# # Reordering of the opening phase: first scores started before the low half of q is ready, second half-group of transposes moved to another PSUM bank, queues of three engines rearranged to match

A Trainium2 kernel in raw Bass, reviewed for correctness before it was run.

## The reference

~~~python
import numpy as np
import jax
import jax.numpy as jnp
def _softmax(x, axis=-1):
    return jax.nn.softmax(x, axis=axis)
def _gelu(x):
    return jax.nn.gelu(x, approximate=True)
def _silu(x):
    return jax.nn.silu(x)
def _sigmoid(x):
    return jax.nn.sigmoid(x)
def _layernorm(x, axis=-1, eps=1e-05):
    m = jnp.mean(x, axis=axis, keepdims=True)
    v = jnp.var(x, axis=axis, keepdims=True)
    return (x - m) / jnp.sqrt(v + eps)
def _scatter_add(tgt, idx, src, axis=0):
    return tgt.at[idx].add(src)
def _segment_sum(src, seg, n):
    return jax.ops.segment_sum(src, seg, n)
kernel_name = 'mk_adj_preln_d1_adj_r2_1bc152'
def setup_inputs(seed: int=0):
    np.random.seed(seed)
    _w = jnp.asarray
    def _rec_inputs():
        import jax
        import jax.numpy as jnp
        _gk = jax.random.key(seed)
        x = -0.0002928 + 1 * jax.random.normal(jax.random.fold_in(_gk, 1), (4096, 256), jnp.float32)
        _w = (1.0 + jnp.arange(4096, dtype=jnp.float32)) ** (-0.5)
        _w = _w / _w.mean()
        _pij = jnp.clip(0.00195312 * _w[:, None] * _w[None, :], 0.0, 1.0)
        _a = jax.random.uniform(jax.random.fold_in(_gk, 2), (4096, 4096)) < _pij
        _a = jnp.logical_or(_a, jnp.swapaxes(_a, -1, -2))
        _a = jnp.logical_or(_a, jnp.eye(4096, dtype=bool))
        _af = _a.astype(jnp.float32)
        _af = _af * jax.random.uniform(jax.random.fold_in(_gk, 3), (4096, 4096), jnp.float32, 0.05, 5.41998)
        adj = _af
        return (x, adj)
    x, adj = _rec_inputs()
    def _L0_gnn_setup():
        import jax, jax.numpy as jnp
        import numpy as np
        N = 4096
        D = 256
        key = jax.random.key(seed)
        ks = jax.random.split(key, 6)
        s = 1.0 / np.sqrt(D)
        return {'x': jax.random.normal(ks[0], (N, D), jnp.float32), 'spatial_encoding': jax.random.normal(ks[1], (N, N), jnp.float32), 'edge_encoding': jax.random.normal(ks[2], (N, N), jnp.float32), 'Wq': jax.random.normal(ks[3], (D, D), jnp.float32) * s, 'bq': jnp.zeros((D,), jnp.float32), 'Wk': jax.random.normal(ks[4], (D, D), jnp.float32) * s, 'bk': jnp.zeros((D,), jnp.float32), 'Wv': jax.random.normal(ks[5], (D, D), jnp.float32) * s, 'bv': jnp.zeros((D,), jnp.float32)}
    _L0_gnn_all = _L0_gnn_setup()
    _L0_gnn_in = {k: v for k, v in _L0_gnn_all.items() if k in ('Wq', 'bq', 'Wk', 'bk', 'Wv', 'bv')}
    del _L0_gnn_all
    return {'x': x, 'adj': adj, 'L0_gnn_Wq': _L0_gnn_in['Wq'], 'L0_gnn_bq': _L0_gnn_in['bq'], 'L0_gnn_Wk': _L0_gnn_in['Wk'], 'L0_gnn_bk': _L0_gnn_in['bk'], 'L0_gnn_Wv': _L0_gnn_in['Wv'], 'L0_gnn_bv': _L0_gnn_in['bv']}
def reference(x, adj, L0_gnn_Wq, L0_gnn_bq, L0_gnn_Wk, L0_gnn_bk, L0_gnn_Wv, L0_gnn_bv):
    import jax
    import jax.numpy as jnp
    def _L0_gnn_ref(x, spatial_encoding, edge_encoding, Wq, bq, Wk, bk, Wv, bv):
        import jax, jax.numpy as jnp
        import numpy as np
        N = 4096
        D = 256
        q = x @ Wq.T + bq
        k = x @ Wk.T + bk
        v = x @ Wv.T + bv
        scale = 1.0 / jnp.sqrt(jnp.asarray(q.shape[-1], q.dtype))
        a = q @ k.T * scale + spatial_encoding + edge_encoding
        attn = jax.nn.softmax(a, axis=-1)
        return attn @ v
    h = jnp.maximum(_layernorm(x, axis=-1), 0.0)
    x = x + _L0_gnn_ref(h, adj, adj, L0_gnn_Wq, L0_gnn_bq, L0_gnn_Wk, L0_gnn_bk, L0_gnn_Wv, L0_gnn_bv)
    return x
_drawn_inputs = setup_inputs
def setup_inputs(seed=0):
    import zlib
    import numpy as np
    out = dict(_drawn_inputs(seed))
    spreads = {'L0_gnn_bq': (0.0, 0.71), 'L0_gnn_bk': (0.0, 0.8), 'L0_gnn_bv': (0.0, 0.1)}
    factors = {}
    for name, (base, spread) in spreads.items():
        noise = np.random.default_rng([zlib.crc32(name.encode()), seed]).standard_normal(out[name].shape)
        drawn = base * np.exp(spread * noise) if base else spread * noise
        out[name] = jnp.asarray(drawn.astype(out[name].dtype))
    for name, factor in factors.items():
        out[name] = (out[name] * factor).astype(out[name].dtype)
    return out
~~~

## The kernel before

This version passed the check below.

~~~python
import concourse.bass as bass
from concourse import mybir
from contextlib import ExitStack
def graph_attention_kernel(nc, x_groups, adj_units, w_pack, b_pack, bv, out):
    f32 = mybir.dt.float32
    f32r = mybir.dt.float32r
    ALU = mybir.AluOpType
    ACT = mybir.ActivationFunctionType
    AX = mybir.AxisListType
    P = 128
    D = 256
    DB = D // P
    GROUPS, _, GT, _ = x_groups.shape
    TILES = GROUPS * GT
    BLOCKS, UNITS = adj_units.shape[0], adj_units.shape[1]
    QB = adj_units.shape[4]
    QS = QB // P
    KT = adj_units.shape[3]
    BANK = KT * QB
    STEPS = BLOCKS * UNITS
    LAG = UNITS + 6
    HOLD = (STEPS - 5, STEPS - 2)
    WARM = 9
    BRIDGE = 1
    Q1_GROUP = GROUPS - 1
    SPLIT_PARTS = 4
    PARTS = GROUPS + 1
    XB = 3
    RING = 23
    PB = 3
    FIRST = UNITS
    EPS = 1e-5
    QSCALE = 0.5 * float(D) ** -0.5
    VW = D + 2
    WC = D + VW
    WB = DB * WC + DB * D
    EARLY_GROUPS = 5
    TURNED = (0, BLOCKS - 1)
    MAXES = (1, 1, 2, 4, 6, 9, 12, 2 * GROUPS - 1)
    term_spill = [nc.dram_tensor(f"term_spill{n}", [TILES, P], f32, kind="Internal").ap() for n in range(2)]
    ctx = ExitStack()
    with ctx:
        def sb(name, shape, dt=f32, within=ctx):
            return within.enter_context(nc.sbuf_tensor(name, shape, dt))
        def sem(name):
            return ctx.enter_context(nc.semaphore(name))
        hT = sb("hT", [P, 2, DB, TILES * P], f32r)
        v = sb("v", [P, TILES, D + VW], f32r)
        qhl = sb("qhl", [P, 2, 2, DB, QB], f32r)
        G = sb("G", [P, 2, DB, D], f32r)
        ident = sb("ident", [P, P])
        bv_rows = sb("bv_rows", [P, D])
        acc = sb("acc", [P, BANK])
        row_max = sb("row_max", [P, QS])
        row_shift = sb("row_shift", [P, QS])
        max_rows = sb("max_rows", [P, QS, P])
        m_row = sb("m_row", [P, QB])
        term_row = sb("term_row", [P, QB])
        row_terms = sb("row_terms", [P, 2, TILES])
        terms_turned = sb("terms_turned", [P, 2, TILES])
        primed = sb("primed", [P, 4])
        query_bias = sb("query_bias", [P, DB])
        term_bias = sb("term_bias", [P, 1])
        inv_sum = sb("inv_sum", [P, QS])
        ring_a = sb("ring_a", [P, FIRST, BANK])
        with ExitStack() as early:
            wqk = sb("wqk", [P, 2, DB, WC], f32r, early)
            w_all = sb("w_all", [P, WB], f32, early)
        with ExitStack() as later:
            x_third = sb("x_third", [P, GT, D], f32, later)
            sb("between", [P, 3, BANK], f32, later)
            v_full = sb("v_full", [P, 2, 2, D], f32, later)
        ring_b = sb("ring_b", [P, RING - FIRST, BANK])
        sb("early_end", [P, 2 * 2 * DB + 2 * DB])
        with ExitStack() as prelude:
            x_pair = sb("x_pair", [P, 2, GT, D], f32, prelude)
            wv_T = sb("wv_T", [P, 2, DB, VW], f32r, prelude)
            stats = sb("stats", [P, GT, 6], f32, prelude)
            mean_var = sb("mean_var", [P, XB, GT, 2], f32, prelude)
            var_eps = sb("var_eps", [P, GT], f32, prelude)
            minus_mean = sb("minus_mean", [P, GT], f32, prelude)
            minus_half = sb("minus_half", [P, GT], f32, prelude)
            rstd = sb("rstd", [P, XB, GT], f32, prelude)
            offset = sb("offset", [P, XB, GT], f32, prelude)
            bias_cols = sb("bias_cols", [P, DB], f32, prelude)
            ones = sb("ones", [P, P], f32, prelude)
            bias_products = sb("bias_products", [P, DB], f32, prelude)
            bias_sum = sb("bias_sum", [P, 1], f32, prelude)
        p_hi = sb("p_hi", [P, PB, KT, QB], f32r)
        p_lo = sb("p_lo", [P, PB, KT, QB], f32r)
        x_res = sb("x_res", [P, QS, D])
        ps = ctx.enter_context(nc.psum_tensor("ps", [P, 8, BANK], f32))
        S_BANK, E_BANK, O_BANK, A_BANK, X_BANK = 0, 2, 4, 6, 7
        HT_BANK, V_BANKS = 2, (4, 6)
        wqk_nat = w_all[:, 0:DB * WC].rearrange("p (o i) -> p o i", o=DB)
        wv_nat = w_all[:, DB * WC:WB].rearrange("p (i o) -> p i o", i=DB)
        bk_col = wqk_nat[:, :, 2 * D]
        def slot(s):
            n = s % RING
            return ring_a[:, n, :] if n < FIRST else ring_b[:, n - FIRST, :]
        def slot_tiles(s):
            return slot(s).rearrange("p (k q) -> p k q", k=KT)
        def rows(g):
            return x_third[:, :, :] if g % XB == 2 else x_pair[:, g % XB]
        def part_of(p):
            if p < 2:
                return 0, range(p * GT // 2, (p + 1) * GT // 2)
            return p - 1, range(GT)
        def by_vector(p):
            return 3 if p == 2 else GT // 2
        def v_bank(g, pair):
            return V_BANKS[0 if g == GROUPS - 1 else pair]
        def o_bank(b):
            return S_BANK if b == BLOCKS - 1 else O_BANK
        def q_at(b, ob):
            return ps[:, S_BANK, 0:QB] if (b, ob) == (0, 1) else ps[:, X_BANK, ob * QB:(ob + 1) * QB]
        def early_terms(b):
            return QS * b < GT * EARLY_GROUPS
        def over_pe(b):
            return sum(t < b for t in TURNED)
        def due(s):
            return None if s in HOLD else s - LAG - sum(h < s for h in HOLD)
        def bank_tiles(n):
            return ps[:, n, :].rearrange("p (k q) -> p k q", k=KT)
        s_w = [sem(f"wq_wk_chunk_loaded{o}") for o in range(DB)]
        s_wv = sem("wv_biases_loaded")
        s_bv = sem("bv_loaded")
        s_bc = sem("bias_columns_loaded")
        s_x0 = [sem(f"x_tile_loaded{j}") for j in range(GT)]
        s_x = [sem(f"x_rows_loaded{b}") for b in range(XB)]
        s_adj = [sem(f"adj_loaded{n}") for n in range(RING)]
        s_xr = sem("x_res_loaded")
        s_out = sem("out_stored")
        s_ones = sem("ones_made")
        s_zero = sem("ident_zeroed")
        s_ident = sem("ident_made")
        s_const = sem("constants_made")
        s_nhi = sem("wq_wk_hi_written")
        s_nlo = sem("wq_wk_lo_written")
        s_whi = sem("wv_hi_written")
        s_wlo = sem("wv_lo_written")
        s_bb = sem("bias_products_ready")
        s_bsum = sem("bias_products_added")
        s_g = sem("G_done")
        s_ghi = sem("G_hi_written")
        s_glo = sem("G_lo_written")
        s_bmm = sem("wk_bq_done")
        s_qb = sem("query_bias_written")
        s_bqk = sem("bq_bk_done")
        s_term = sem("term_bias_written")
        s_uhi = sem("wq_bk_hi_written")
        s_ulo = sem("wq_bk_lo_written")
        s_stat = sem("bn_stats_done")
        s_mv = sem("mean_var_ready")
        s_ve = sem("var_eps_ready")
        s_rstd = sem("rstd_ready")
        s_mm = sem("minus_mean_ready")
        s_off = sem("offset_ready")
        s_norm = sem("x_normalized")
        s_norm2 = sem("two_x_tiles_normalized")
        s_vfull = sem("v_copied")
        s_ht = sem("h_transposed")
        s_hhi = sem("h_hi_written")
        s_hlo = sem("h_lo_written")
        s_vmm = sem("v_projected")
        s_vhi = sem("v_hi_written")
        s_vlo = sem("v_lo_written")
        s_qmm = sem("q_projected")
        s_qhi = sem("q_hi_written")
        s_qlo = sem("q_lo_written")
        s_score = sem("scores_done")
        s_add = sem("logits_written")
        s_kept = sem("first_block_max_kept")
        s_acc = sem("running_max_written")
        s_cols = sem("key_halves_joined")
        s_tz = sem("row_terms_zeroed")
        s_tturn = sem("row_terms_turned")
        s_tst = [sem(f"row_terms_spilled{n}") for n in range(2)]
        s_tin = sem("term_row_loaded")
        s_prime = sem("all_reduce_primed")
        s_max = sem("max_over_partitions")
        s_mt = sem("term_row_added")
        s_mrow = sem("term_row_taken_off")
        s_turn = sem("max_turned")
        s_red = sem("row_max_reduced")
        s_shift = sem("row_max_shifted")
        s_rows = sem("row_max_spread")
        s_bcast = sem("row_max_broadcast")
        s_m = sem("row_max_in_rows")
        s_sub = sem("max_subtracted")
        s_exp = sem("exp_written")
        s_phi = sem("p_hi_written")
        s_plo = sem("p_lo_written")
        s_pv = sem("pv_done")
        s_inv = sem("inv_sum_ready")
        s_xb = sem("x_res_biased")
        s_fin = sem("result_ready")
        s_half = sem("first_query_tile_done")
        s_last = sem("first_query_tile_ready")
        block = ctx.enter_context(nc.Block())
        @block.sync
        def _(sp):
            def load_adj(s):
                if s >= RING:
                    sp.wait_ge(s_exp, s - RING + 1)
                sp.dma_start(slot(s), adj_units[s // UNITS, s % UNITS].rearrange("p k q -> p (k q)"))\
                    .then_inc(s_adj[s % RING], 16)
            def load_x(g):
                if g == 2:
                    sp.wait_ge(s_g, 1)
                if g >= XB:
                    sp.wait_ge(s_ht, DB * (g - XB + 2))
                sp.dma_start(rows(g), x_groups[g]).then_inc(s_x[g % XB], 16)
            def spill_terms(n):
                sp.wait_ge(s_tturn, n + 1)
                for c in range(P // 32):
                    sp.dma_start(term_spill[n][:, 32 * c:32 * c + 32], terms_turned[32 * c:32 * c + 32, n])\
                        .then_inc(s_tst[n], 16)
            def load_terms(b):
                n = 0 if early_terms(b) else 1
                sp.wait_ge(s_tst[n], 16 * (P // 32))
                if b - over_pe(b) > 0:
                    sp.wait_ge(s_mrow, b - over_pe(b))
                sp.dma_start(term_row[:, :], bass.AP(term_spill[n].tensor, b * QB, [[0, P], [1, QB]])).then_inc(s_tin, 16)
            def load_x_res(b):
                if b > 0:
                    sp.wait_ge(s_out, 16 * b)
                sp.dma_start(x_res[:, :, :], x_groups[b * QS // GT, :, b * QS % GT:b * QS % GT + QS])\
                    .then_inc(s_xr, 16)
            def store(b):
                sp.wait_ge(s_fin, b + 1)
                sp.dma_start(out[b], x_res[:, :, :]).then_inc(s_out, 16)
            for j in range(GT):
                if j == GT // 2:
                    sp.wait_ge(s_x0[0], 16)
                sp.dma_start(rows(0)[:, j], x_groups[0, :, j]).then_inc(s_x0[j], 16)
            load_x(1)
            sp.dma_start(bv_rows[:, :], bass.AP(bv.tensor, 0, [[0, P], [1, D]])).then_inc(s_bv, 16)
            for s in range(2):
                load_adj(s)
            for g in range(2, GROUPS):
                load_x(g)
                load_adj(2 * g - 2)
                load_adj(2 * g - 1)
            for s in range(2 * GROUPS - 2, FIRST):
                load_adj(s)
            sp.wait_ge(s_glo, 1)
            sp.wait_ge(s_bmm, 1)
            sp.wait_ge(s_ht, DB * (GROUPS - 1))
            for s in range(FIRST, RING - 2):
                load_adj(s)
            spill_terms(0)
            sp.wait_ge(s_vlo, 2 * GROUPS)
            for s in range(RING - 2, RING):
                load_adj(s)
            for s in range(RING, STEPS + UNITS):
                if s < STEPS:
                    load_adj(s)
                b, u = (s - RING) // UNITS, (s - RING) % UNITS
                if b >= 1 and u == 2:
                    store(b - 1)
                if u == 1 and b + 1 < BLOCKS and b + 1 not in TURNED:
                    load_terms(b + 1)
                if s == RING + 2:
                    spill_terms(1)
                if u == 4:
                    if b == 0:
                        sp.wait_ge(s_vmm, TILES // 2)
                    load_x_res(b)
            for i in range(QS):
                sp.wait_ge((s_last, s_fin)[i], (1, BLOCKS)[i])
                sp.dma_start(out[BLOCKS - 1, :, i], x_res[:, i]).then_inc(s_out, 16)
            sp.wait_ge(s_out, 16 * (BLOCKS - 1 + QS))
        @block.gpsimd
        def _(pool):
            nc.gpsimd.memset(ones[:, :], 1.0).then_inc(s_ones, 1)
            nc.gpsimd.memset(ident[:, :], 0.0).then_inc(s_zero, 1)
            pool.wait_ge(s_zero, 1)
            nc.gpsimd.affine_select(out=ident[:, :], in_=ident[:, :], compare_op=ALU.not_equal, fill=1.0,
                                    base=0, pattern=[[-1, P]], channel_multiplier=1).then_inc(s_ident, 1)
            nc.gpsimd.memset(minus_half[:, :], -0.5)
            nc.gpsimd.memset(row_terms[:, :, :], 0.0).then_inc(s_tz, 1)
            nc.gpsimd.memset(v[:, :, D:VW].bitcast(f32), 1.0).then_inc(s_const, 1)
            pool.wait_ge(s_const, 1)
            def make_rstd(p):
                g, tiles = part_of(p)
                at = slice(tiles[0], tiles[-1] + 1)
                pool.wait_ge(s_ve, p + 1)
                nc.gpsimd.tensor_tensor(rstd[:, g % XB, at], var_eps[:, at], minus_half[:, at], ALU.pow)\
                    .then_inc(s_rstd, 1)
                if p == 0:
                    return
                if p > 1:
                    pool.wait_ge(s_off, p - 1)
                nc.gpsimd.tensor_scalar(minus_mean[:, at], mean_var[:, g % XB, at, 0], -1.0, 0.0, ALU.mult, ALU.add)\
                    .then_inc(s_mm, 1)
                pool.wait_ge(s_mm, p)
                pool.wait_ge(s_rstd, p + 1)
                nc.gpsimd.tensor_tensor(offset[:, g % XB, at], minus_mean[:, at], rstd[:, g % XB, at], ALU.mult)\
                    .then_inc(s_off, 1)
            def v_lo(g, pair):
                pool.wait_ge(s_vhi, 2 * g + pair + 1)
                t = GT * g + 2 * pair
                nc.gpsimd.tensor_tensor(v[:, t:t + 2, VW:VW + D], v_full[:, pair], v[:, t:t + 2, 0:D].bitcast(f32),
                                        ALU.subtract).then_inc(s_vlo, 1)
            make_rstd(0)
            pool.wait_ge(s_bc, 16)
            for ob in range(DB):
                pool.wait_ge(s_w[ob], 16)
            nc.gpsimd.tensor_tensor(bias_products[:, :], bias_cols[:, :], bk_col, ALU.mult).then_inc(s_bb, 1)
            pool.wait_ge(s_bb, 1)
            nc.gpsimd.tensor_tensor(bias_sum[:, :], bias_products[:, 0:1], bias_products[:, 1:2], ALU.add)\
                .then_inc(s_bsum, 1)
            pool.wait_ge(s_whi, 1)
            pool.wait_ge(s_norm2, 1)
            nc.gpsimd.tensor_tensor(wv_T[:, 1, :, 0:D], wv_nat, wv_T[:, 0, :, 0:D].bitcast(f32), ALU.subtract)\
                .then_inc(s_wlo, 1)
            for p in range(1, XB):
                make_rstd(p)
            for g in range(GROUPS):
                v_lo(g, 0)
                if g == 0:
                    make_rstd(XB)
                v_lo(g, 1)
                if g + XB < GROUPS:
                    make_rstd(g + XB + 1)
            def maximum(b):
                n = b - over_pe(b) + 1
                if n == 1:
                    nc.gpsimd.partition_all_reduce(primed[:, :], ident[:, 0:4], P, bass.bass_isa.ReduceOp.max)\
                        .then_inc(s_prime, 1)
                pool.wait_ge(s_cols, b + 1)
                pool.wait_ge(s_sub, UNITS * b)
                nc.gpsimd.partition_all_reduce(m_row[:, :], max_rows.ap().rearrange("p i n -> p (i n)"), P,
                                               bass.bass_isa.ReduceOp.max).then_inc(s_max, 1)
                pool.wait_ge(s_max, n)
                pool.wait_ge(s_tin, 16 * n)
                nc.gpsimd.tensor_tensor(m_row[:, :], m_row[:, :], term_row[:, :], ALU.add).then_inc(s_mt, 1)
                pool.wait_ge(s_mt, n)
                nc.gpsimd.tensor_tensor(m_row[:, :], m_row[:, :], term_row[:, :], ALU.subtract).then_inc(s_mrow, 1)
                pool.wait_ge(s_mrow, n)
            pool.wait_ge(s_bv, 16)
            for w in range(STEPS):
                b, u = w // UNITS, w % UNITS
                if u == 0 and b in TURNED:
                    pool.wait_ge(s_m, over_pe(b) + 1)
                elif u == 0:
                    maximum(b)
                m = m_row[:, :].rearrange("p (one q) -> p one q", one=1).broadcast_to([P, KT, QB])
                nc.gpsimd.tensor_tensor(slot_tiles(w), slot_tiles(w), m, ALU.subtract).then_inc(s_sub, 1)
                if u == UNITS - 4:
                    pool.wait_ge(s_xr, 16 * (b + 1))
                    at = bv_rows[:, :].rearrange("p (one d) -> p one d", one=1).broadcast_to([P, QS, D])
                    nc.gpsimd.tensor_tensor(x_res[:, :, :], x_res[:, :, :], at, ALU.add).then_inc(s_xb, 1)
        @block.tensor
        def _(pe):
            def keep_warm(n):
                for _ in range(n):
                    nc.tensor.matmul(ps[:, X_BANK, 0:P], ones[:, :], ones[:, :], start=True, stop=True)
            pe.wait_ge(s_ones, 1)
            keep_warm(WARM)
            def transpose_h(p):
                g, tiles = part_of(p)
                if p != 1 and p < SPLIT_PARTS:
                    pe.wait_ge(s_norm2, max(p, 1))
                if p > 0:
                    pe.wait_ge(s_norm, p)
                    pe.wait_ge(s_hlo, p)
                for ib in range(DB):
                    for j in tiles:
                        last = nc.tensor.transpose(ps[:, HT_BANK + ib, j * P:(j + 1) * P],
                                                   rows(g)[:, j, ib * P:(ib + 1) * P], ident[:, :])
                    last.then_inc(s_ht, 1)
            def split_product(dst, lhs, rhs):
                n = 0
                for ib in range(DB):
                    for a, c in ((0, 0), (1, 0), (0, 1)):
                        last = nc.tensor.matmul(dst, lhs(a, ib), rhs(c, ib), start=(n == 0), stop=(n == 3 * DB - 1))
                        n += 1
                return last
            def multiply_weights():
                def product(ob, a, c):
                    for m in range(DB):
                        last = nc.tensor.matmul(ps[:, V_BANKS[0] + m, 0:VW], wqk[:, a, ob, m * P:(m + 1) * P],
                                                wqk[:, c, ob, D:WC], start=(a + c + ob == 0),
                                                stop=(a == 1 and ob == DB - 1))
                    return last
                pe.wait_ge(s_nhi, 1)
                product(0, 0, 0)
                keep_warm(BRIDGE)
                pe.wait_ge(s_nhi, 2)
                product(1, 0, 0)
                for ob in range(DB):
                    pe.wait_ge(s_nlo, ob + 1)
                    product(ob, 0, 1)
                    last = product(ob, 1, 0)
                last.then_inc(s_g, 1)
            def multiply_query_bias():
                pe.wait_ge(s_bc, 16)
                for m in range(DB):
                    for ob in range(DB):
                        last = nc.tensor.matmul(ps[:, S_BANK + 1, m:m + 1], wqk_nat[:, ob, D + m * P:D + (m + 1) * P],
                                                bias_cols[:, ob:ob + 1], start=(ob == 0), stop=(ob == DB - 1))
                last.then_inc(s_bmm, 1)
            def multiply_bias_pair():
                pe.wait_ge(s_bsum, 1)
                nc.tensor.matmul(ps[:, V_BANKS[1], 0:1], ones[:, :], bias_sum[:, :], start=True, stop=True)\
                    .then_inc(s_bqk, 1)
            def project_q(b):
                if b == 2:
                    pe.wait_ge(s_m, 1)
                for ob in range(DB):
                    last = split_product(ps[:, X_BANK, ob * QB:(ob + 1) * QB],
                                         lambda a, ib: G[:, a, ib, ob * P:(ob + 1) * P],
                                         lambda a, ib: hT[:, a, ib, b * QB:(b + 1) * QB])
                last.then_inc(s_qmm, 1)
            def project_first_q():
                for a, c in ((0, 0), (1, 0), (0, 1)):
                    if c == 1:
                        multiply_bias_pair()
                    pe.wait_ge((s_hhi, s_glo, s_hlo)[a + 2 * c], 1)
                    for ob in range(DB):
                        for ib in range(DB):
                            last = nc.tensor.matmul(q_at(0, ob), G[:, a, ib, ob * P:(ob + 1) * P], hT[:, c, ib, 0:QB],
                                                    start=(a + c + ib == 0), stop=(c == 1 and ib == DB - 1))
                last.then_inc(s_qmm, 1)
            def project_v(g, pair):
                if g > 0:
                    pe.wait_ge(s_vhi, 2 * g + pair if v_bank(g, pair) != V_BANKS[pair] else 2 * (g - 1) + pair + 1)
                for n in range(2):
                    t = GT * g + 2 * pair + n
                    last = split_product(ps[:, v_bank(g, pair) + n, 0:VW],
                                         lambda a, ib: hT[:, a, ib, t * P:(t + 1) * P],
                                         lambda c, ib: wv_T[:, c, ib, :])
                last.then_inc(s_vmm, 1)
            def scores(s):
                b, u = s // UNITS, s % UNITS
                if u == 0:
                    pe.wait_ge(s_qlo, b + 1)
                if s >= 2:
                    pe.wait_ge(s_add, s - 1)
                for k in range(KT):
                    at = (KT * u + k) * P
                    last = split_product(ps[:, S_BANK + s % 2, k * QB:(k + 1) * QB],
                                         lambda a, ib: hT[:, a, ib, at:at + P],
                                         lambda c, ib: qhl[:, b % 2, c, ib, :])
                last.then_inc(s_score, 1)
            def turn_max(b):
                pe.wait_ge(s_cols, b + 1)
                if b == 0:
                    pe.wait_ge(s_vhi, 2 * GROUPS - 2)
                if b + 1 < BLOCKS:
                    pe.wait_ge(s_qlo, b + 2)
                for i in range(QS):
                    last = nc.tensor.transpose(ps[:, X_BANK, i * P:(i + 1) * P], max_rows[:, i, :],
                                               ident[:, :])
                last.then_inc(s_turn, 1)
            def spread_max(b):
                pe.wait_ge(s_rows, over_pe(b) + 1)
                for i in range(QS):
                    last = nc.tensor.transpose(ps[:, X_BANK, i * P:(i + 1) * P], max_rows[:, i, :], ident[:, :])
                last.then_inc(s_bcast, 1)
            def weigh_values(w):
                b, u = w // UNITS, w % UNITS
                if w == 0:
                    pe.wait_ge(s_vlo, 2 * GROUPS)
                if u == 0 and b == BLOCKS - 1:
                    pe.wait_ge(s_add, STEPS)
                elif u == 0 and b > 0:
                    pe.wait_ge(s_fin, b)
                pe.wait_ge(s_plo, w + 1)
                for i in range(QS):
                    for k in range(KT):
                        n = KT * u + k
                        hi = p_hi[:, w % PB, k, i * P:(i + 1) * P]
                        lo = p_lo[:, w % PB, k, i * P:(i + 1) * P]
                        at = o_bank(b) + i
                        nc.tensor.matmul(ps[:, at, 0:VW], hi, v[:, n, 0:VW], start=(n == 0), stop=False)
                        nc.tensor.matmul(ps[:, at, 0:VW], lo, v[:, n, 0:VW], start=False, stop=False)
                        last = nc.tensor.matmul(ps[:, at, 0:D], hi, v[:, n, VW:VW + D], start=False,
                                                stop=(n == TILES - 1))
                    if w == STEPS - 1 and i == 0:
                        last.then_inc(s_half, 1)
                last.then_inc(s_pv, 1)
            multiply_weights()
            pe.wait_ge(s_ident, 1)
            transpose_h(0)
            multiply_query_bias()
            project_first_q()
            pe.wait_ge(s_wlo, 1)
            pe.wait_ge(s_ulo, 1)
            project_v(0, 0)
            transpose_h(1)
            scores(0)
            transpose_h(2)
            pe.wait_ge(s_term, 1)
            project_v(0, 1)
            scores(1)
            for g in range(1, GROUPS):
                pe.wait_ge(s_hlo, g + 2)
                project_v(g, 0)
                if g + 1 < GROUPS:
                    transpose_h(g + 2)
                if g == Q1_GROUP:
                    pe.wait_ge(s_vhi, 2 * g)
                    project_q(1)
                scores(2 * g)
                if g + 1 < GROUPS:
                    project_v(g, 1)
                    scores(2 * g + 1)
            scores(FIRST - 1)
            for s in range(FIRST, STEPS + LAG + len(HOLD)):
                b, u = s // UNITS, s % UNITS
                if s < STEPS:
                    scores(s)
                if s == FIRST:
                    project_v(GROUPS - 1, 1)
                if s == FIRST:
                    turn_max(0)
                if s == FIRST + 1:
                    spread_max(0)
                if u == UNITS // 2 and b + 1 < BLOCKS:
                    project_q(b + 1)
                if s not in HOLD and due(s) >= 0:
                    weigh_values(due(s))
                if s == STEPS:
                    turn_max(BLOCKS - 1)
                if s == STEPS + 1:
                    spread_max(BLOCKS - 1)
        @block.scalar
        def _(act):
            for ob in range(DB):
                nc.scalar.dma_start(w_all[:, ob * WC:(ob + 1) * WC], w_pack[:, ob * WC:(ob + 1) * WC])\
                    .then_inc(s_w[ob], 16)
            nc.scalar.dma_start(w_all[:, DB * WC:], w_pack[:, DB * WC:WB]).then_inc(s_wv, 16)
            nc.scalar.dma_start(bias_cols[:, :], b_pack).then_inc(s_bc, 16)
            for ob in range(DB):
                act.wait_ge(s_w[ob], 16)
                nc.scalar.copy(wqk[:, 0, ob], wqk_nat[:, ob]).then_inc(s_nhi, 1)
            def h_hi(p):
                g, tiles = part_of(p)
                act.wait_ge(s_ht, DB * p + DB)
                nc.scalar.activation(hT[:, 0, :, (g * GT + tiles[0]) * P:(g * GT + tiles[-1] + 1) * P],
                                     ps[:, HT_BANK:HT_BANK + DB, tiles[0] * P:(tiles[-1] + 1) * P],
                                     ACT.Relu).then_inc(s_hhi, 1)
            def normalize(p):
                g, tiles = part_of(p)
                if 1 < p < SPLIT_PARTS:
                    tiles = tiles[by_vector(p):]
                act.wait_ge(s_off, p)
                for j in tiles:
                    last = nc.scalar.activation(rows(g)[:, j], rows(g)[:, j], ACT.Identity,
                                                bias=offset[:, g % XB, j:j + 1], scale=rstd[:, g % XB, j:j + 1])
                last.then_inc(s_norm, 1)
            def q_hi(b):
                act.wait_ge(s_qmm, b + 1)
                if b >= 2:
                    act.wait_ge(s_score, UNITS * (b - 1))
                for ob in range(DB):
                    nc.scalar.activation(qhl[:, b % 2, 0, ob, :], q_at(b, ob), ACT.Identity,
                                         bias=query_bias[:, ob:ob + 1]).then_inc(s_qhi, 1)
            def v_hi(g, pair):
                act.wait_ge(s_vmm, 2 * g + pair + 1)
                if g > 0:
                    act.wait_ge(s_vlo, 2 * (g - 1) + pair + 1)
                t = GT * g + 2 * pair
                if t == 0:
                    act.wait_ge(s_tz, 1)
                at = ps[:, v_bank(g, pair):v_bank(g, pair) + 2, :]
                nc.scalar.copy(v_full[:, pair], at[:, :, 0:D])
                nc.scalar.copy(v[:, t:t + 2, 0:D], at[:, :, 0:D])
                nc.scalar.activation(row_terms[:, 0 if g < EARLY_GROUPS else 1, t:t + 2], at[:, :, D], ACT.Identity, bias=term_bias[:, :],
                                     scale=QSCALE).then_inc(s_vhi, 1)
            act.wait_ge(s_wv, 16)
            nc.scalar.copy(wv_T[:, 0, :, 0:D], wv_nat).then_inc(s_whi, 1)
            act.wait_ge(s_g, 1)
            nc.scalar.mul(G[:, 0], ps[:, V_BANKS[0]:V_BANKS[0] + DB, 0:D], QSCALE).then_inc(s_ghi, 1)
            h_hi(0)
            act.wait_ge(s_glo, 1)
            nc.scalar.copy(wv_T[:, 0, :, D:VW], ps[:, V_BANKS[0]:V_BANKS[0] + DB, D:VW]).then_inc(s_uhi, 1)
            act.wait_ge(s_bmm, 1)
            nc.scalar.mul(query_bias[:, :], ps[:, S_BANK + 1, 0:DB], QSCALE).then_inc(s_qb, 1)
            act.wait_ge(s_qb, 1)
            normalize(1)
            q_hi(0)
            act.wait_ge(s_bqk, 1)
            nc.scalar.mul(term_bias[:, :], ps[:, V_BANKS[1], 0:1], QSCALE).then_inc(s_term, 1)
            h_hi(1)
            normalize(2)
            act.wait_ge(s_wlo, 1)
            act.wait_ge(s_term, 1)
            v_hi(0, 0)
            h_hi(2)
            v_hi(0, 1)
            normalize(3)
            for g in range(1, GROUPS):
                v_hi(g, 0)
                if g + 1 < GROUPS:
                    h_hi(g + 2)
                if g == Q1_GROUP:
                    q_hi(1)
                if g + 2 < GROUPS:
                    normalize(g + 3)
                v_hi(g, 1)
            def exponential(w):
                act.wait_ge(s_sub, w + 1)
                if w >= 2:
                    act.wait_ge(s_plo, w - 1)
                nc.scalar.activation(ps[:, E_BANK + w % 2, :], slot(w), ACT.Exp, scale=2.0).then_inc(s_exp, 1)
            def write_p_hi(w):
                act.wait_ge(s_exp, w + 1)
                if w >= PB:
                    act.wait_ge(s_pv, w - PB + 1)
                nc.scalar.copy(p_hi[:, w % PB], bank_tiles(E_BANK + w % 2)).then_inc(s_phi, 1)
            def keep_max(b):
                act.wait_ge(s_bcast, over_pe(b) + 1)
                if b > 0:
                    act.wait_ge(s_sub, UNITS * b)
                nc.scalar.copy(m_row[:, :], ps[:, X_BANK, 0:QB]).then_inc(s_m, 1)
            for s in range(FIRST, STEPS + LAG + len(HOLD)):
                b, u = s // UNITS, s % UNITS
                if s not in HOLD and 0 <= due(s) + 1 < STEPS:
                    write_p_hi(due(s) + 1)
                if s in (FIRST + 1, STEPS + 2):
                    keep_max(b - 1)
                if s not in HOLD and 0 <= due(s) + 2 < STEPS:
                    exponential(due(s) + 2)
                if u == UNITS // 2 and b + 1 < BLOCKS:
                    q_hi(b + 1)
        @block.vector
        def _(dve):
            def tile_stats(g, j):
                if g == 0:
                    dve.wait_ge(s_x0[j], 16)
                elif j == 0:
                    dve.wait_ge(s_mv, g + 1)
                    dve.wait_ge(s_x[g % XB], 16 * (g // XB + (1 if g % XB else 0)))
                nc.vector.bn_stats(stats[:, j], rows(g)[:, j]).then_inc(s_stat, 1)
            def part_stats(p):
                g, tiles = part_of(p)
                dve.wait_ge(s_stat, GT * g + tiles[-1] + 1)
                for j in tiles:
                    last = nc.vector.bn_aggr(mean_var[:, g % XB, j], stats[:, j])
                last.then_inc(s_mv, 1)
                dve.wait_ge(s_mv, p + 1)
                if p > 0:
                    dve.wait_ge(s_rstd, p)
                at = slice(tiles[0], tiles[-1] + 1)
                nc.vector.tensor_scalar(var_eps[:, at], mean_var[:, g % XB, at, 1], EPS, 1.0, ALU.add, ALU.mult)\
                    .then_inc(s_ve, 1)
            def normalize(p):
                g, tiles = part_of(p)
                dve.wait_ge(s_rstd, p + 1)
                for j in tiles[:by_vector(p)]:
                    last = nc.vector.tensor_scalar(rows(g)[:, j], rows(g)[:, j], mean_var[:, g % XB, j, 0:1],
                                                   rstd[:, g % XB, j:j + 1], ALU.subtract, ALU.mult)
                last.then_inc(s_norm2, 1)
            def h_lo(p):
                g, tiles = part_of(p)
                dve.wait_ge(s_hhi, p + 1)
                hi, lo = (hT[:, a, :, (g * GT + tiles[0]) * P:(g * GT + tiles[-1] + 1) * P] for a in range(2))
                nc.vector.scalar_tensor_tensor(lo, ps[:, HT_BANK:HT_BANK + DB, tiles[0] * P:(tiles[-1] + 1) * P], 0.0,
                                               hi.bitcast(f32), ALU.max, ALU.subtract).then_inc(s_hlo, 1)
            def q_lo(b):
                dve.wait_ge(s_qhi, DB * b + DB)
                for ob in range(DB):
                    last = nc.vector.scalar_tensor_tensor(qhl[:, b % 2, 1, ob, :], q_at(b, ob),
                                                          query_bias[:, ob:ob + 1], qhl[:, b % 2, 0, ob, :].bitcast(f32),
                                                          ALU.add, ALU.subtract)
                last.then_inc(s_qlo, 1)
            def add_adj(s):
                dve.wait_ge(s_score, s + 1)
                dve.wait_ge(s_adj[s % RING], 16 * (s // RING + 1))
                nc.vector.tensor_tensor(slot(s), ps[:, S_BANK + s % 2, :], slot(s), ALU.add).then_inc(s_add, 1)
            def running_max(s):
                b, u = s // UNITS, s % UNITS
                if u == 0:
                    return
                dve.wait_ge(s_add, s + 1)
                kept = acc[:, :] if b == 0 else ps[:, A_BANK, :]
                first = slot(s - 1) if u == 1 else kept
                to = acc[:, :] if u == UNITS - 1 else kept
                if b == 0 and u > 1:
                    dve.wait_ge(s_kept, u - 1)
                last = nc.vector.tensor_tensor(to, first, slot(s), ALU.max)
                if b == 0 and u < UNITS - 1:
                    last.then_inc(s_kept, 1)
                if u == UNITS - 1:
                    last.then_inc(s_acc, 1)
                    dve.wait_ge(s_acc, b + 1)
                    if b == 1:
                        dve.wait_ge(s_bcast, 1)
                    elif b > 1:
                        dve.wait_ge(s_max, b - over_pe(b))
                    halves = acc[:, :].rearrange("p (k i n) -> p k i n", k=KT, i=QS)
                    nc.vector.tensor_tensor(max_rows[:, :, :], halves[:, 0], halves[:, 1], ALU.max)\
                        .then_inc(s_cols, 1)
            def reduce_max(b):
                n = over_pe(b) + 1
                dve.wait_ge(s_turn, n)
                nc.vector.tensor_reduce(out=row_max[:, :], in_=ps[:, X_BANK, 0:QB].rearrange("p (i k) -> p i k", i=QS),
                                        axis=AX.X, op=ALU.max).then_inc(s_red, 1)
                term = row_terms[:, 0 if early_terms(b) else 1, QS * b:QS * b + QS]
                dve.wait_ge(s_red, n)
                nc.vector.tensor_tensor(row_shift[:, :], row_max[:, :], term, ALU.add).then_inc(s_shift, 1)
                dve.wait_ge(s_shift, n)
                wide = [a.rearrange("p (i one) -> p i one", one=1).broadcast_to([P, QS, P])
                        for a in (row_shift[:, :], term)]
                nc.vector.tensor_tensor(max_rows[:, :, :], wide[0], wide[1], ALU.subtract).then_inc(s_rows, 1)
            def turn_terms(n, groups):
                dve.wait_ge(s_vhi, 2 * groups)
                nc.vector.transpose(terms_turned[:, n], row_terms[:, n]).then_inc(s_tturn, 1)
            def write_p_lo(w):
                dve.wait_ge(s_phi, w + 1)
                nc.vector.tensor_tensor(p_lo[:, w % PB], bank_tiles(E_BANK + w % 2), p_hi[:, w % PB].bitcast(f32),
                                        ALU.subtract).then_inc(s_plo, 1)
            def finish(b):
                dve.wait_ge(s_pv, UNITS * (b + 1))
                nc.vector.reciprocal(inv_sum[:, :], ps[:, O_BANK:O_BANK + QS, D]).then_inc(s_inv, 1)
                dve.wait_ge(s_inv, b + 1)
                dve.wait_ge(s_xb, b + 1)
                for i in range(QS):
                    last = nc.vector.scalar_tensor_tensor(x_res[:, i], ps[:, O_BANK + i, 0:D], inv_sum[:, i:i + 1],
                                                          x_res[:, i], ALU.mult, ALU.add)
                last.then_inc(s_fin, 1)
            def finish_last():
                dve.wait_ge(s_xb, BLOCKS)
                for i in range(QS):
                    dve.wait_ge((s_half, s_pv)[i], (1, STEPS)[i])
                    at = o_bank(BLOCKS - 1) + i
                    nc.vector.reciprocal(inv_sum[:, i:i + 1], ps[:, at, D:D + 1]).then_inc(s_inv, 1)
                    dve.wait_ge(s_inv, BLOCKS + i)
                    nc.vector.scalar_tensor_tensor(x_res[:, i], ps[:, at, 0:D], inv_sum[:, i:i + 1], x_res[:, i],
                                                   ALU.mult, ALU.add).then_inc((s_last, s_fin)[i], 1)
            for j in range(GT // 2):
                tile_stats(0, j)
            part_stats(0)
            for ob in range(DB):
                dve.wait_ge(s_nhi, ob + 1)
                nc.vector.tensor_tensor(wqk[:, 1, ob], wqk_nat[:, ob], wqk[:, 0, ob].bitcast(f32),
                                        ALU.subtract).then_inc(s_nlo, 1)
            normalize(0)
            for j in range(GT // 2, GT):
                tile_stats(0, j)
            dve.wait_ge(s_ghi, 1)
            nc.vector.scalar_tensor_tensor(G[:, 1], ps[:, V_BANKS[0]:V_BANKS[0] + DB, 0:D], QSCALE,
                                           G[:, 0].bitcast(f32), ALU.mult, ALU.subtract).then_inc(s_glo, 1)
            part_stats(1)
            h_lo(0)
            dve.wait_ge(s_uhi, 1)
            nc.vector.tensor_tensor(wv_T[:, 1, :, D:VW], ps[:, V_BANKS[0]:V_BANKS[0] + DB, D:VW],
                                    wv_T[:, 0, :, D:VW].bitcast(f32), ALU.subtract).then_inc(s_ulo, 1)
            for j in range(GT):
                tile_stats(1, j)
            part_stats(2)
            q_lo(0)
            normalize(2)
            h_lo(1)
            for j in range(GT):
                tile_stats(2, j)
            part_stats(3)
            h_lo(2)
            normalize(3)
            add_adj(0)
            for j in range(GT):
                tile_stats(3, j)
            part_stats(4)
            for g in range(1, GROUPS):
                add_adj(2 * g - 1)
                if g == 1:
                    h_lo(g + 2)
                if g + XB < GROUPS:
                    for j in range(GT):
                        tile_stats(g + XB, j)
                    part_stats(g + XB + 1)
                if 1 < g < GROUPS - 1:
                    h_lo(g + 2)
                first, behind = MAXES[g - 1], MAXES[g]
                for s in range(first, (first + behind) // 2):
                    running_max(s)
                if g == Q1_GROUP:
                    q_lo(1)
                add_adj(2 * g)
                for s in range((first + behind) // 2, behind):
                    running_max(s)
                if g == EARLY_GROUPS:
                    turn_terms(0, EARLY_GROUPS)
            add_adj(FIRST - 1)
            for s in range(FIRST, STEPS + LAG + len(HOLD) + 1):
                b, u = s // UNITS, s % UNITS
                if s not in HOLD and 0 < due(s) < STEPS and due(s) % UNITS == 0:
                    finish(due(s) // UNITS - 1)
                if s - 1 < STEPS:
                    running_max(s - 1)
                if u == 1 and b - 1 in TURNED:
                    reduce_max(b - 1)
                if s == FIRST + 3:
                    turn_terms(1, GROUPS)
                if s not in HOLD and 0 <= due(s) + 1 < STEPS:
                    write_p_lo(due(s) + 1)
                if s < STEPS:
                    add_adj(s)
                if u == UNITS // 2 and b + 1 < BLOCKS:
                    q_lo(b + 1)
            finish_last()
def kernel(**inputs):
    import numpy as np
    import concourse.bacc as bacc
    from concourse.bass_utils import run_bass_kernel_spmd
    P, QB, KT, GT = 128, 256, 2, 4
    x = np.asarray(inputs["x"])
    adj = np.asarray(inputs["adj"])
    n, d = x.shape
    wq, wk, wv = (np.asarray(inputs[f"L0_gnn_W{c}"]) for c in "qkv")
    bq, bk, bv = (np.asarray(inputs[f"L0_gnn_b{c}"]) for c in "qkv")
    def halves(a):
        return a.reshape(d // P, P, -1).transpose(1, 0, 2).reshape(P, -1)
    def columns(a):
        return a.reshape(d // P, P).T
    pad = np.zeros((P, d // P, 2), np.float32)
    pad[:, :, 0] = columns(bk)
    chunks = [halves(wq).reshape(P, -1, d), halves(wk).reshape(P, -1, d), pad]
    arrays = {
        "in_x": np.ascontiguousarray(x.reshape(-1, GT, P, d).transpose(0, 2, 1, 3)),
        "in_adj": np.ascontiguousarray(
            adj.reshape(n // QB, QB, n // (KT * P), KT, P).transpose(0, 2, 4, 3, 1)),
        "in_w": np.ascontiguousarray(np.concatenate(
            [np.concatenate(chunks, axis=2).reshape(P, -1), halves(wv.T)], axis=1)),
        "in_b": np.ascontiguousarray(columns(bq)),
        "in_bv": np.ascontiguousarray(bv),
    }
    nc = bacc.Bacc("TRN2", target_bir_lowering=False, num_devices=1)
    args = [nc.dram_tensor(k, a.shape, mybir.dt.from_np(a.dtype), kind="ExternalInput").ap()
            for k, a in arrays.items()]
    out = nc.dram_tensor("out", [n // QB, P, QB // P, d], mybir.dt.float32, kind="ExternalOutput").ap()
    graph_attention_kernel(nc, *args, out)
    result = run_bass_kernel_spmd(nc, [arrays], core_ids=[0])
    return result.results[0]["out"].transpose(0, 2, 1, 3).reshape(n, d)
~~~

## The change

The change shortens the start-up of the attention kernel by keeping TensorE busy while q's low half and the next normalized rows are still being made. The first score unit starts on q's high half alone. It places the transposes of x tiles 2 and 3 in the middle of its accumulation, and finishes once q's low half has arrived. To allow this, those transposes move into bank 6, q's second half and the query-bias product swap banks 0 and 1, and the ScalarE and GpSimd queues are reordered so that each result is made in the order in which it is needed.

~~~diff
--- before.py
+++ after.py
@@ -109,12 +109,17 @@
         def by_vector(p):
             return 3 if p == 2 else GT // 2
         def v_bank(g, pair):
             return V_BANKS[0 if g == GROUPS - 1 else pair]
+        def ht_banks(p, at):
+            if p == 1:
+                halves = ps[:, V_BANKS[1], :].rearrange("p (b n) -> p b n", b=DB)
+                return halves[:, :, at.start - GT // 2 * P:at.stop - GT // 2 * P]
+            return ps[:, HT_BANK:HT_BANK + DB, at]
         def o_bank(b):
             return S_BANK if b == BLOCKS - 1 else O_BANK
         def q_at(b, ob):
-            return ps[:, S_BANK, 0:QB] if (b, ob) == (0, 1) else ps[:, X_BANK, ob * QB:(ob + 1) * QB]
+            return ps[:, S_BANK + 1, 0:QB] if (b, ob) == (0, 1) else ps[:, X_BANK, ob * QB:(ob + 1) * QB]
         def early_terms(b):
             return QS * b < GT * EARLY_GROUPS
         def over_pe(b):
             return sum(t < b for t in TURNED)
@@ -317,11 +322,11 @@
                 .then_inc(s_wlo, 1)
             for p in range(1, XB):
                 make_rstd(p)
             for g in range(GROUPS):
-                v_lo(g, 0)
                 if g == 0:
                     make_rstd(XB)
+                v_lo(g, 0)
                 v_lo(g, 1)
                 if g + XB < GROUPS:
                     make_rstd(g + XB + 1)
             def maximum(b):
@@ -364,12 +369,13 @@
                 if p != 1 and p < SPLIT_PARTS:
                     pe.wait_ge(s_norm2, max(p, 1))
                 if p > 0:
                     pe.wait_ge(s_norm, p)
-                    pe.wait_ge(s_hlo, p)
+                if p > 1:
+                    pe.wait_ge(s_hlo, 1 if p == 2 else p)
                 for ib in range(DB):
                     for j in tiles:
-                        last = nc.tensor.transpose(ps[:, HT_BANK + ib, j * P:(j + 1) * P],
+                        last = nc.tensor.transpose(ht_banks(p, slice(j * P, (j + 1) * P))[:, ib],
                                                    rows(g)[:, j, ib * P:(ib + 1) * P], ident[:, :])
                     last.then_inc(s_ht, 1)
             def split_product(dst, lhs, rhs):
                 n = 0
@@ -398,9 +404,9 @@
             def multiply_query_bias():
                 pe.wait_ge(s_bc, 16)
                 for m in range(DB):
                     for ob in range(DB):
-                        last = nc.tensor.matmul(ps[:, S_BANK + 1, m:m + 1], wqk_nat[:, ob, D + m * P:D + (m + 1) * P],
+                        last = nc.tensor.matmul(ps[:, S_BANK, m:m + 1], wqk_nat[:, ob, D + m * P:D + (m + 1) * P],
                                                 bias_cols[:, ob:ob + 1], start=(ob == 0), stop=(ob == DB - 1))
                 last.then_inc(s_bmm, 1)
             def multiply_bias_pair():
                 pe.wait_ge(s_bsum, 1)
@@ -443,8 +449,20 @@
                     at = (KT * u + k) * P
                     last = split_product(ps[:, S_BANK + s % 2, k * QB:(k + 1) * QB],
                                          lambda a, ib: hT[:, a, ib, at:at + P],
                                          lambda c, ib: qhl[:, b % 2, c, ib, :])
+                last.then_inc(s_score, 1)
+            def first_scores():
+                pe.wait_ge(s_qhi, DB)
+                for k in range(KT):
+                    for n, (a, c) in enumerate(((0, 0), (1, 0), (0, 1))):
+                        if (k, c) == (0, 1):
+                            pe.wait_ge(s_term, 1)
+                            transpose_h(1)
+                            pe.wait_ge(s_qlo, 1)
+                        for ib in range(DB):
+                            last = nc.tensor.matmul(ps[:, S_BANK, k * QB:(k + 1) * QB], hT[:, a, ib, k * P:(k + 1) * P],
+                                                    qhl[:, 0, c, ib, :], start=(n + ib == 0), stop=(c == 1 and ib == DB - 1))
                 last.then_inc(s_score, 1)
             def turn_max(b):
                 pe.wait_ge(s_cols, b + 1)
                 if b == 0:
@@ -489,12 +507,11 @@
             project_first_q()
             pe.wait_ge(s_wlo, 1)
             pe.wait_ge(s_ulo, 1)
             project_v(0, 0)
-            transpose_h(1)
-            scores(0)
+            first_scores()
             transpose_h(2)
-            pe.wait_ge(s_term, 1)
+            pe.wait_ge(s_hlo, 2)
             project_v(0, 1)
             scores(1)
             for g in range(1, GROUPS):
                 pe.wait_ge(s_hlo, g + 2)
@@ -540,9 +557,9 @@
             def h_hi(p):
                 g, tiles = part_of(p)
                 act.wait_ge(s_ht, DB * p + DB)
                 nc.scalar.activation(hT[:, 0, :, (g * GT + tiles[0]) * P:(g * GT + tiles[-1] + 1) * P],
-                                     ps[:, HT_BANK:HT_BANK + DB, tiles[0] * P:(tiles[-1] + 1) * P],
+                                     ht_banks(p, slice(tiles[0] * P, (tiles[-1] + 1) * P)),
                                      ACT.Relu).then_inc(s_hhi, 1)
             def normalize(p):
                 g, tiles = part_of(p)
                 if 1 < p < SPLIT_PARTS:
@@ -578,20 +595,20 @@
             h_hi(0)
             act.wait_ge(s_glo, 1)
             nc.scalar.copy(wv_T[:, 0, :, D:VW], ps[:, V_BANKS[0]:V_BANKS[0] + DB, D:VW]).then_inc(s_uhi, 1)
             act.wait_ge(s_bmm, 1)
-            nc.scalar.mul(query_bias[:, :], ps[:, S_BANK + 1, 0:DB], QSCALE).then_inc(s_qb, 1)
+            nc.scalar.mul(query_bias[:, :], ps[:, S_BANK, 0:DB], QSCALE).then_inc(s_qb, 1)
             act.wait_ge(s_qb, 1)
-            normalize(1)
-            q_hi(0)
             act.wait_ge(s_bqk, 1)
             nc.scalar.mul(term_bias[:, :], ps[:, V_BANKS[1], 0:1], QSCALE).then_inc(s_term, 1)
+            q_hi(0)
+            normalize(1)
+            normalize(2)
             h_hi(1)
-            normalize(2)
+            h_hi(2)
             act.wait_ge(s_wlo, 1)
             act.wait_ge(s_term, 1)
             v_hi(0, 0)
-            h_hi(2)
             v_hi(0, 1)
             normalize(3)
             for g in range(1, GROUPS):
                 v_hi(g, 0)
@@ -658,9 +675,9 @@
             def h_lo(p):
                 g, tiles = part_of(p)
                 dve.wait_ge(s_hhi, p + 1)
                 hi, lo = (hT[:, a, :, (g * GT + tiles[0]) * P:(g * GT + tiles[-1] + 1) * P] for a in range(2))
-                nc.vector.scalar_tensor_tensor(lo, ps[:, HT_BANK:HT_BANK + DB, tiles[0] * P:(tiles[-1] + 1) * P], 0.0,
+                nc.vector.scalar_tensor_tensor(lo, ht_banks(p, slice(tiles[0] * P, (tiles[-1] + 1) * P)), 0.0,
                                                hi.bitcast(f32), ALU.max, ALU.subtract).then_inc(s_hlo, 1)
             def q_lo(b):
                 dve.wait_ge(s_qhi, DB * b + DB)
                 for ob in range(DB):
~~~

## The check

The check is the build for the chip, then a run in the instruction-level simulator with its race detector on. The run must end, and the outputs must be finite and agree with the reference within bounds. The ways it can end:

A. it passes
B. a data race: two accesses to the same memory (SBUF, PSUM or DRAM) that nothing orders, a PSUM bank conflict among them
C. a semaphore race: a wait that different increments can meet, or an increment or clear that is not ordered with a wait and can change what the wait sees
D. deadlock or hang: instructions wait on each other for ever, whether the build finds the cycle, the simulator stops, or the run times out
E. NaN or inf turns up in an output or on the way
F. wrong values: finite, but they differ from the reference by more than the check allows
G. a read of memory that was never written or still holds another tile's data, or an access out of bounds
H. the build refuses the kernel: no space, an operand or instruction that the hardware rules do not allow, or a check of the builder such as low-precision accumulation
I. the chip stops the program with an error

## The review, before the run

Sizes: GROUPS=8, GT=4, DB=2, KT=2, QB=256. Part 0 is tiles 0–1, part 1 is tiles 2–3, and part 2 is group 1.

**Bank 6 (least trusted).** Its first three uses now come in turn.
- `multiply_bias_pair` writes column 0, and ScalarE reads it into `term_bias` and raises `s_term`. PE waits `pe.wait_ge(s_term, 1)` before `transpose_h(1)`.
- The transposes fill 2×256 = 512 columns. The offset `at.start - GT // 2 * P` gives 0 and 128 for tiles 2 and 3, and 0:256 for the whole part. That is exactly one bank, with the same [P,2,256] shape as the `hT` slice.
- `h_hi(1)` reads bank 6, then `h_lo(1)` reads it after `s_hhi` ≥ 2. `project_v(0, 1)` overwrites banks 6 and 7 after the new `pe.wait_ge(s_hlo, 2)`.
- Bank 7 held q's first half. Its last reader is `q_lo(0)`, covered by `s_qlo` ≥ 1 inside `first_scores`.

**Banks 0 and 1.**
- The query-bias product is now in bank 0 and q's second half in bank 1.
- `first_scores` writes bank 0 after `pe.wait_ge(s_qhi, DB)`. ScalarE raises `s_qhi` only after its wait on `s_qb`, so the bias read is finished.
- `q_lo(0)` may still read banks 1 and 7 while PE writes banks 0 and 6, so there is no bank conflict.
- `scores(1)` overwrites bank 1 after `s_qlo` ≥ 1. Its `hT` tiles 2–3 are covered by `s_hlo` ≥ 2.

**Banks 2 and 3.** `transpose_h(2)` now waits for `s_hlo` ≥ 1 only. Part 1 no longer lives there, and `h_lo(0)` follows `h_hi(0)`, so both readers of part 0 are done. From part 3 on the wait is unchanged.

**Banks 4 and 5.** `project_v(0, 0)` still follows `s_ulo`. Unchanged.

**Operands of `first_scores`.**
- `hT` tiles 0–1, high and low, are covered by the waits on `s_hhi` and `s_hlo` in `project_first_q`. q high is covered by `s_qhi`, q low by `s_qlo`.
- The branch `(k, c) == (0, 1)` is taken once, so `s_ht` runs 2, 4, 6 as `h_hi` expects.
- The `start` and `stop` flags give one group per k. The interposed transposes go to another bank, so they do not clear bank 0's written bits. For k=1 the start comes after k=0 has ended.

**Deadlock trace.**
- ScalarE runs `term_bias`, `q_hi(0)`, `normalize(1)`, `normalize(2)`, `h_hi(1)`, `h_hi(2)`, `v_hi(0,0)`.
- `s_bqk` needs `s_bsum` from GpSimd and nothing later from ScalarE.
- `normalize(2)` needs `s_off` ≥ 2, hence `part_stats(2)`, which VectorE does before `q_lo(0)`.
- `h_hi(1)` needs `transpose_h(1)`, hence `s_norm` ≥ 1, already raised. `h_hi(2)` needs `s_norm2` ≥ 2, `s_norm` ≥ 2 and `s_qlo` ≥ 1, none of which waits on `v_hi`.
- GpSimd's earlier `make_rstd(XB)` needs `s_ve` ≥ 4, so `h_lo(1)`, which does not depend on `v_lo(0,0)`. `v_hi(0,·)` has no `s_vlo` wait.
- `normalize(3)` follows `v_hi(0,1)`, which needs `project_v(0,1)`; PE issues that before `transpose_h(3)`. No cycle.

**Overlaid SBUF.** `v_full` lies over `w_all` elements 504–1528. `v_hi(0,0)` still follows the waits on `s_bmm`, `s_wlo` and `s_term`, which cover PE's bias product, the GpSimd `wv_nat` read and the `bk_col` read. `load_x(3)` waits `s_ht` ≥ 4, which still means parts 0 and 1 are transposed. `x_third` is unchanged.

**Semaphores.** Each touched semaphore has one incrementing engine and rises in that engine's order. `s_norm`, `s_hhi` and `s_hlo` keep their order by part.

**Numerics.** The same three split products are summed in another order, a change at rounding level only. No shape, dtype or allocation changes elsewhere.

Chances: A 93%, B 3%, C 0.5%, D 1.5%, E 0.3%, F 0.7%, G 0.5%, H 0.4%, I 0.1%.
Forecast: A.

## The result

The version passed the check. It also gave the right result on a Trainium2 chip.

## Which parts matter

Each of these was run through the same check:

- the change without its part at lines 368 to 402 (from `pe.wait_ge(s_hlo, p)`) of the kernel before: read memory that it had not written, or went out of bounds ("RuntimeError: Attempt to read data for psum tensor ps (id: 1) accessed memory that's uninitialized")
- the change without its part at lines 447 to 496 (from `last.then_inc(s_score, 1)`) of the kernel before: failed with a data race ("RaceCondition: Single-core race (core 0) / READ(hT) without proper synchronization with prior op WRITE(hT) which is Activation instruction #18, but this READ is only synchronized with Activation instructions through #17. / Prior Instruction I-8474 : ACT Activation wait:S[h_transposed]>=4 out=[dt.float32r@hT_set+256:[[16384, 128], [4096, 2], [1, 256]]] in=[dt.float32@ps_set+3072:[[4096, 128], [1, 512]], 0, 1, 0] func=ActivationFunctionType.Relu  update:S[h_hi_written]++1")
- the change without its part at lines 544 to 589 (from `ps[:, HT_BANK:HT_BANK + DB, tiles[0] * P:(tiles[-1] + 1) * P],`) of the kernel before: read memory that it had not written, or went out of bounds ("RuntimeError: Attempt to read data for psum tensor ps (id: 1) accessed memory that's uninitialized")

## Why

**hT tiles 2–3.** The change weakens the wait in `transpose_h` for part 2 to `s_hlo` ≥ 1, because part 1 has left banks 2 and 3. That old wait also protected the high and low halves of `hT` tiles 2 and 3. The new `pe.wait_ge(s_hlo, 2)` before `project_v(0, 1)`, the first matmuls to read those tiles, takes over that duty.

A run supports this. Without the part at lines 447 to 496, which holds that wait and `first_scores`, the detector reported a read of `hT` unordered with ScalarE's write. The printed message does not name the reading engine; VectorE's `h_lo(1)` waits for `s_hhi` ≥ 2, so the reader is on PE. The write's input starts at `ps_set+3072`, which is 6 × 512: bank 6, so it is `h_hi(1)`. Counting ScalarE's four DMA starts and the thirteen compute instructions before `h_hi(1)` makes it number 18, as reported. Number 17 is the one activation of `normalize(2)`, which `transpose_h(2)` waits for through `s_norm` ≥ 2.

**Writer and readers of a moved buffer.** Part 1's transposes are written through `ht_banks` by PE and read through it by `h_hi` and `h_lo`. The query-bias product is written by PE and read by ScalarE in bank 0. Two runs left one side behind: lines 368 to 402 (PE) and lines 544 to 589 (ScalarE). Each ended in a read of uninitialized `ps`. In both, query bias and part 1 are split between old and new banks. The message does not name the failing read; in ScalarE's order the query-bias read comes first.

**Bank 6.** Its first uses in order are the bias pair, part 1's transposes, and V of tile 2.
- The bias pair's reader is ordered before the transposes by `pe.wait_ge(s_term, 1)`. `s_norm` ≥ 1 covers it too, since ScalarE now makes `term_bias` before `normalize(1)`.
- The transposes fill 2 × 256 columns, and `at.start - GT // 2 * P` gives 0 and 128. `h_hi(1)` reads first, and `h_lo(1)` follows through `s_hhi` ≥ 2.
- `pe.wait_ge(s_hlo, 2)` keeps `project_v(0, 1)` behind both readers.

**Banks 0 and 1.** `first_scores` can write bank 0 while q's low half is still unmade, so q's second half must lie elsewhere; `q_at` now puts it in bank 1. Left in bank 0, nothing would keep it from being overwritten before `q_lo(0)` read it (not run). The query-bias read in bank 0 is over when `s_qhi` reaches 2, since `q_hi(0)` follows `act.wait_ge(s_qb, 1)`. `scores(1)` writes bank 1 after `s_qlo` ≥ 1.

**The open accumulation.** `transpose_h(1)` runs inside the first key tile's group. It writes bank 6, so bank 0's written-bits stay. Four transposes share bank 6, but nothing accumulates there. The second key tile's `start` clears bank 0's bits only after the first group has ended, because `k` is the outer loop. Transposes sent to bank 0 that open groups of their own would have cleared the bits of the open group (not run).

**Progress.** In PE's order, `transpose_h(1)` stands before `transpose_h(2)` and `project_v(0, 0)` before both. ScalarE's order, `normalize(1)`, `normalize(2)`, `h_hi(1)`, `h_hi(2)`, `v_hi(0, 0)`, therefore asks only for results PE can already give. `normalize(2)` needs `s_off` ≥ 2, which comes from `part_stats(2)` and GpSimd, both ahead of anything that needs `v_hi`. GpSimd's earlier `make_rstd(XB)` needs `part_stats(3)`, which follows `h_lo(1)`. By the same count its old place, behind `v_lo(0, 0)`, would also make progress, so that move looks like timing only (not run).

**Not settled.** No run left out the `q_at` and `ht_banks` part, the GpSimd swap, or the `s_term` wait alone. No time is shown, so whether the start-up became shorter is unknown.

## On a chip

The version gave the right result on a Trainium2 chip, so no broken result is left to explain. By the Trainium skill's page "PSUM — Partial Sum Buffer", colliding accesses to a bank can return wrong data, near the edge of their overlap even without an error. Such a collision depends on timing, so one right result does not by itself prove every bank hand-over; the waits in the code have to be checked for that.

## The review in hindsight

The forecast was right. The step that decided it was following each moved buffer from its last old reader to its next writer. In particular the review credited the new `pe.wait_ge(s_hlo, 2)` with both bank 6 and `hT` tiles 2–3, and the run without that part raced on exactly those tiles.

One small flaw: it listed the `hT` cover under `scores(1)`, while `project_v(0, 1)` reads tiles 2 and 3 earlier in PE's order. That does not change the verdict, since the wait stands before both.

It also named only `s_term` as the guard of the bias-pair read in bank 6. The reordered ScalarE queue makes `s_norm` ≥ 1 a second guard.

## What to carry to other kernels

When a wait is weakened because a buffer moved, list everything else the old wait ordered, and find the line that now orders it. Here one wait on `s_hlo` guarded both a PSUM bank and tiles of `hT`, and the run without the replacement raced on the tiles.
When a PSUM region moves, check that the writer and every reader moved together; two runs with one side left behind read uninitialized memory.
When other TensorE work is put inside an open accumulation group, check that it targets another bank, since the Trainium skill's page "PSUM — Partial Sum Buffer" says a matmul that opens a group clears the written-bits of the whole bank in the quadrants it writes.
